# A change to a kernel

A Trainium2 kernel in raw Bass. Each change is traced through the code before it is run; then its result is given, and at the end why.

## The inputs

From the reference program:

~~~python
kernel_name = 'mk_hybrid_d1_jaxref_r4_cbfbf7'
_drawn_inputs = setup_inputs
def setup_inputs(seed: int=0):
    np.random.seed(seed)
    _w = jnp.asarray
    def _L0_attn_a_setup():
        import jax, jax.numpy as jnp
        import numpy as np
        D_MODEL = 256
        N_HEAD = 16
        SEQ = 512
        BATCH = 2
        key = jax.random.key(seed)
        x = jax.random.normal(key, (BATCH, SEQ, D_MODEL), dtype=jnp.float32)
        return {'x': x}
    _L0_attn_a_in = _L0_attn_a_setup()
    def _L0_attn_b_setup():
        import jax, jax.numpy as jnp
        import numpy as np
        B, S, D = (4, 512, 256)
        GAMMA = 1.0
        key = jax.random.key(seed)
        ks = jax.random.split(key, 9)
        scale = 1.0 / np.sqrt(D)
        return {'x': jax.random.normal(ks[0], (B, S, D), dtype=jnp.float32), 'Wq': jax.random.normal(ks[1], (D, D), dtype=jnp.float32) * scale, 'bq': jax.random.normal(ks[2], (D,), dtype=jnp.float32) * 0.01, 'Wk': jax.random.normal(ks[3], (D, D), dtype=jnp.float32) * scale, 'bk': jax.random.normal(ks[4], (D,), dtype=jnp.float32) * 0.01, 'Wv': jax.random.normal(ks[5], (D, D), dtype=jnp.float32) * scale, 'bv': jax.random.normal(ks[6], (D,), dtype=jnp.float32) * 0.01, 'Wo': jax.random.normal(ks[7], (D, D), dtype=jnp.float32) * scale, 'bo': jax.random.normal(ks[8], (D,), dtype=jnp.float32) * 0.01}
    _L0_attn_b_in = _L0_attn_b_setup()
    def _L0_ffn_setup():
        import jax, jax.numpy as jnp
        import numpy as np
        B, T, D, F_FF, E, K = (8, 512, 256, 1024, 8, 2)
        key = jax.random.key(seed)
        ks = jax.random.split(key, 6)
        s = 1.0 / np.sqrt(D)
        return {'x': jax.random.normal(ks[0], (B, T, D), jnp.float32), 'Wr': jax.random.normal(ks[1], (D, E), jnp.float32) * s, 'W1': jax.random.normal(ks[2], (E, D, F_FF), jnp.float32) * s, 'b1': jax.random.normal(ks[3], (E, F_FF), jnp.float32) * 0.01, 'W2': jax.random.normal(ks[4], (E, F_FF, D), jnp.float32) * (1.0 / np.sqrt(F_FF)), 'b2': jax.random.normal(ks[5], (E, D), jnp.float32) * 0.01}
    _L0_ffn_in = _L0_ffn_setup()
    _d = {'L0_attn_a_x': _L0_attn_a_in['x'], 'L0_attn_b_Wq': _L0_attn_b_in['Wq'], 'L0_attn_b_bq': _L0_attn_b_in['bq'], 'L0_attn_b_Wk': _L0_attn_b_in['Wk'], 'L0_attn_b_bk': _L0_attn_b_in['bk'], 'L0_attn_b_Wv': _L0_attn_b_in['Wv'], 'L0_attn_b_bv': _L0_attn_b_in['bv'], 'L0_attn_b_Wo': _L0_attn_b_in['Wo'], 'L0_attn_b_bo': _L0_attn_b_in['bo'], 'L0_ffn_Wr': _L0_ffn_in['Wr'], 'L0_ffn_W1': _L0_ffn_in['W1'], 'L0_ffn_b1': _L0_ffn_in['b1'], 'L0_ffn_W2': _L0_ffn_in['W2'], 'L0_ffn_b2': _L0_ffn_in['b2']}
    _x0 = _d['L0_attn_a_x']
    _d['L0_attn_a_x'] = jax.random.normal(jax.random.fold_in(jax.random.key(seed), 1), (2, 2048, 256), dtype=_x0.dtype)
    del _x0
    return _d
def setup_inputs(seed=0):
    import zlib
    import numpy as np
    out = dict(_drawn_inputs(seed))
    spreads = {}
    factors = {'L0_attn_b_bv': 7.633, 'L0_attn_b_bo': 8.0, 'L0_ffn_b1': 8.0, 'L0_ffn_b2': 6.736}
    for name, (base, spread) in spreads.items():
        noise = np.random.default_rng([zlib.crc32(name.encode()), seed]).standard_normal(out[name].shape)
        drawn = base * np.exp(spread * noise) if base else spread * noise
        out[name] = jnp.asarray(drawn.astype(out[name].dtype))
    for name, factor in factors.items():
        out[name] = (out[name] * factor).astype(out[name].dtype)
    return out
~~~

## The kernel

This version passes the check below. Parts that the changes do not touch are left out, as marked.

~~~python
from contextlib import ExitStack
import numpy as np
import concourse.bass as bass
from concourse import mybir
F32 = mybir.dt.float32
F32R = mybir.dt.float32r
F16 = mybir.dt.float16
U32 = mybir.dt.uint32
I32 = mybir.dt.int32
ALU = mybir.AluOpType
ACT = mybir.ActivationFunctionType
AX = mybir.AxisListType
P = 128
EPS = 1e-5
NB, S, D = 2, 2048, 256
TILES = S // P
CHUNK = 512
CHUNKS = S // CHUNK
TPC = CHUNK // P
KD = D // P
HEADS, HD = 16, 16
PAIRS = HEADS // 2
GROUPS = HEADS // 4
# ... lines 24 to 26 left out
class Program:
    def __init__(self, nc, ctx, args):
        self.nc, self.stage_sems = nc, []
        self.s_out = nc.alloc_semaphore(name="out_stored")
        self.s_x = [[nc.alloc_semaphore(name=f"x_loaded{b}_{c}") for c in range(CHUNKS)] for b in range(NB)]
# ... lines 32 to 36 left out
        sb = self.sb(ctx)
        self.x = sb("x", [P, NB * TILES, D], F32)
        self.ident = sb("ident", [P, P], F32)
        self.ident16 = sb("ident16", [P, P], F16)
        self.ones = sb("ones", [P, P], F32)
# ... lines 42 to 57 left out
    def sb(self, ctx):
        return lambda name, shape, dt: ctx.enter_context(self.nc.sbuf_tensor(name, shape, dt))
    def ps(self, ctx):
        return lambda name, shape, dt: ctx.enter_context(self.nc.psum_tensor(name, shape, dt))
    def sems(self, stage, *names):
        made = [self.nc.alloc_semaphore(name=f"{stage}_{n}") for n in names]
        self.stage_sems += made
        return made
# ... lines 66 to 69 left out
class DistanceInputs:
    def __init__(self, pr, ctx):
        sb = pr.sb(ctx)
        self.pr = pr
# ... lines 74 to 79 left out
    def load(self, sp):
        pr = self.pr
        for n, w in (("v", pr.Wv), ("o", pr.Wo), ("q", pr.Wq), ("k", pr.Wk)):
            sp.dma_start(self.raw[n], w.rearrange("(k p) n -> p k n", p=P)).then_inc(pr.s_dw, 16)
        for i, v in enumerate((pr.bq, pr.bk, pr.bv)):
            sp.dma_start(self.bias_rows[KD * i:KD * i + KD, :], v.rearrange("(k p) -> k p", p=P)).then_inc(pr.s_db, 16)
        sp.dma_start(self.bo_row, pr.bo.rearrange("(o d) -> o d", o=1)).then_inc(pr.s_db, 16)
class Norm:
    CHAIN = 11
    def __init__(self, pr, st, b):
        self.pr, self.b, self.parts = pr, b, 0
        self.s_stats, self.s_aggr, self.s_chain = pr.sems(st, f"stats{b}", f"aggr{b}", f"newton{b}")
    def stats(self, dve, t):
        dve.bn_stats(self.pr.stats[:, t, :], self.pr.x[:, self.b * TILES + t, :]).then_inc(self.s_stats, 1)
    def guess(self, dve, first=0, end=TILES):
        pr, b, self.cut = self.pr, self.b, slice(first, end)
# ... lines 96 to 101 left out
        v, y = pr.vare[:, self.cut], pr.rstd[:, b, self.cut]
        dve.tensor_scalar(v, pr.mv[:, b, self.cut, 1], EPS, None, ALU.add).then_inc(self.s_chain, 1)
# ... lines 104 to 106 left out
    def newton(self, dve, i):
        pr, done = self.pr, self.done + 3 * i
        v, y, a, c = pr.vare[:, self.cut], pr.rstd[:, self.b, self.cut], pr.newton[:, 0, self.cut], pr.newton[:, 1, self.cut]
# ... lines 110 to 125 left out
class Routing:
    def __init__(self, pr, st, b, bank):
        self.pr, self.b, self.bank = pr, b, bank
        (self.s_shift, self.s_shifts, self.s_gathered, self.s_sum, self.s_pooled, self.s_logit, self.s_logits, self.s_best,
         self.s_chosen) = pr.sems(st, f"shift{b}", f"shifts{b}", f"gathered{b}", f"sum{b}", f"pooled{b}", f"logit{b}",
                                  f"logits{b}", f"best{b}", f"chosen{b}")
    def shift(self, dve):
        pr, b = self.pr, self.b
# ... lines 134 to 138 left out
        pr, b = self.pr, self.b
# ... lines 140 to 147 left out
    def sums(self, pe):
        pe.wait_ge(self.s_gathered, TILES)
        for k in range(KD):
            mm = pe.matmul(self.bank[:, k:k + 1], self.pr.gathered[:, k * P:(k + 1) * P], self.pr.ones[:, 0:1], start=True, stop=True)
        mm.then_inc(self.s_sum, 1)
    def mean(self, dve):
        dve.wait_ge(self.s_sum, 1)
        dve.tensor_scalar(self.pr.pooled[:], self.bank[:, 0:KD], 1.0 / S, None, ALU.mult).then_inc(self.s_pooled, 1)
    def products(self, pe):
        pe.wait_ge(self.s_pooled, 1)
        pe.wait_ge(self.pr.s_wr, 16)
        for k in range(KD):
            mm = pe.matmul(self.bank[0:1, 0:E], self.pr.pooled[:, k:k + 1], self.pr.wr[:, k, :], start=(k == 0), stop=(k == KD - 1))
        mm.then_inc(self.s_logit, 1)
    def choose(self, dve):
        pr, b = self.pr, self.b
        dve.wait_ge(self.s_logit, 1)
        dve.tensor_copy(pr.logits[:], self.bank[0:1, 0:E]).then_inc(self.s_logits, 1)
# ... lines 166 to 169 left out
        dve.tensor_tensor(pr.lead[0:1, b:b + 1], pr.best[0:1, 0:1], pr.best[0:1, 1:2], ALU.subtract).then_inc(self.s_chosen, 1)
def load_batch(pr, sp, b):
    for c in range(CHUNKS):
        sp.dma_start(pr.x[:, b * TILES + c * TPC:b * TILES + (c + 1) * TPC, :],
                     pr.x_d[b, c * CHUNK:(c + 1) * CHUNK, :].rearrange("(t p) d -> p t d", p=P)).then_inc(pr.s_x[b][c], 16)
def setup(pr):
    nc = pr.nc
    s_zero, s_made = pr.sems("setup", "zero", "made")
    with ExitStack() as ctx:
        block = ctx.enter_context(nc.Block())
        @block.sync
        def _(sp):
            load_batch(pr, sp, 0)
        @block.gpsimd
        def _(pool):
            pool.memset(pr.ident[:], 0.0).then_inc(s_zero, 1)
            pool.memset(pr.ident16[:], 0.0).then_inc(s_zero, 1)
            pool.memset(pr.ones[:], 1.0).then_inc(s_made, 1)
            pool.wait_ge(s_zero, 2)
            for m in (pr.ident, pr.ident16):
                pool.affine_select(out=m[:], in_=m[:], compare_op=ALU.not_equal, fill=1.0, base=0,
                                   pattern=[[-1, P]], channel_multiplier=1).then_inc(s_made, 1)
def head_attention(pr, distance_inputs):
    nc, x = pr.nc, pr.x
    GH = 4
    GD = GH * HD
    NG = NB * GROUPS
    with ExitStack() as ctx:
        sb, ps = pr.sb(ctx), pr.ps(ctx)
        values = sb("a_values", [P, 2, TILES, GH, 32], F32)
# ... lines 200 to 206 stand in the diff
        rden = sb("a_rden", [P, TPC, GH], F32)
        onorm = sb("a_onorm", [P, TPC, GH, HD], F32)
        scores = ps("a_scores", [P, 2 * SR, CHUNK], F32)
        spare = ps("a_out", [P, 2, CHUNK], F32)
        first_norm = Norm(pr, "a", 0)
# ... lines 212 to 220 stand in the diff
                  "first": [(0, 0, CHUNK, (0, 1), (0, 0))],
                  "pair": [(1, P, 3 * P, (0, 1), (0, 0)), (3, 3 * P, P, (0, 1), (3 * P, 3 * P))],
                  "last": [(2, 2 * P, 2 * P, (0, 0), (0, 2 * P))]}
        UNITS = {"full": 2, "first": 2, "pair": 2, "last": 1}
        TRIANGLES = {"first": [(0, 4)], "pair": [(0, 4), (3, 4)], "last": [(0, 2)]}
        steps, output_end = [], []
        for G, c in outputs:
            steps += [(G, c, "full", kt) for kt in range(TPC * c)]
            steps += [(G, c, kind, TPC * c) for kind in ("first", "pair", "last")]
            output_end.append(len(steps))
        GS = len(steps) // NG
        units = [(n, i) for n, (G, c, kind, kt) in enumerate(steps) for i in range(UNITS[kind])]
        first_unit = [units.index((n, 0)) for n in range(len(steps))] + [len(units)]
        masks_by, masks = [], 0
        for G, c, kind, kt in steps:
            masks += UNITS[kind] * len(TRIANGLES.get(kind, ()))
            masks_by.append(masks)
        done = CHUNKS * GROUPS
        STATS_AT = {done + 1: range(TILES // 2), done + 3: range(TILES // 2, TILES)}
# ... lines 240 to 257 stand in the diff
                    dve.wait_ge(pr.s_x[0][c], 16)
                    for t in range(TPC * c, TPC * (c + 1)):
                        first_norm.stats(dve, t)
                def split(job):
                    G, cc = divmod(job, CHUNKS)
                    b, g = divmod(G, GROUPS)
                    if cc == 0 and G >= 2:
                        dve.wait_ge(s_pv, output_end[CHUNKS * (G - 1) - 1])
                    for t in range(TPC * cc, TPC * (cc + 1)):
                        dve.tensor_scalar(values[:, G % 2, t, :, 0:HD],
                                          x[:, b * TILES + t, GD * g:GD * (g + 1)].rearrange("p (h e) -> p h e", h=GH),
# ... lines 269 to 304 stand in the diff
                place(1)
                split(2)
                split(3)
                for i, (G, c) in enumerate(outputs):
                    b, g = divmod(G, GROUPS)
                    if G + 1 < NG and c >= 2:
                        jobs = [CHUNKS * (G + 1) + 2 * (c - 2) + i for i in range(2)]
                        for job in jobs:
                            split(job)
                        for job in jobs:
                            place(job)
                    if i == 1:
                        place(2)
                        place(3)
                    if i == CHUNKS + 1:
                        for s_chunk in pr.s_x[1]:
                            dve.wait_ge(s_chunk, 16)
                        second_norm.whole(dve)
                    if i in STATS_AT:
                        dve.wait_ge(s_added, CHUNKS * GROUPS)
                        for t in STATS_AT[i]:
                            next_norm.stats(dve, t)
# ... lines 327 to 331 left out
                    dve.wait_ge(s_pv, output_end[i])
                    dve.tensor_copy(osb[:, i % 2, :], spare[:, i % 2, :]).then_inc(s_ocopy, 1)
                    dve.wait_ge(s_oturn, i + 1)
                    o = spare[:, i % 2, :].rearrange("p (t j e) -> p t j e", t=TPC, j=GH)
                    dve.reciprocal(rden[:], o[:, :, :, HD]).then_inc(s_rden, 1)
                    dve.wait_ge(s_rden, i + 1)
                    dve.tensor_tensor(onorm[:], o[:, :, :, 0:HD], rden[:].unsqueeze(3).to_broadcast([P, TPC, GH, HD]),
                                      ALU.mult).then_inc(s_onorm, 1)
                    dve.wait_ge(s_onorm, i + 1)
                    xv = x[:, b * TILES + c * TPC:b * TILES + (c + 1) * TPC, GD * g:GD * (g + 1)]\
                        .rearrange("p t (j e) -> p t j e", j=GH)
                    dve.tensor_tensor(xv, xv, onorm[:], ALU.add).then_inc(s_added, 1)
                    if i == MEAN_AT:
                        routing.mean(dve)
                    if i == CHOOSE_AT:
                        routing.choose(dve)
            @block.scalar
            def _(act):
                for u in range(len(units)):
                    act.wait_ge(s_scores, u + 1)
                    if u >= UR:
                        act.wait_ge(s_pv, units[u - UR][0] + 1)
                    act.activation(probs[:, u % UR], scores[:, 2 * (u % SR):2 * (u % SR) + 2, :], ACT.Exp, scale=HD ** -0.5)\
# ... lines 355 to 374 stand in the diff
                            blocks = probs[:, u % UR].rearrange("p h (q n) -> p (h q) n", n=P)
                            for first, apart in TRIANGLES[kind]:
# ... lines 377 to 384 stand in the diff
                routed = []
# ... lines 386 to 411 stand in the diff
                    pe.wait_ge(s_ocopy, i + 1)
                    for t in range(TPC):
                        mm = pe.transpose(spare[:, i % 2, t * P:(t + 1) * P], osb[:, i % 2, t * P:(t + 1) * P], pr.ident[:])
                    mm.then_inc(s_oturn, 1)
                    turns[1] += 1
                def products(n):
                    G, c, kind, kt = steps[n]
                    i = CHUNKS * G + c
                    if kt == 0 and kind in ("full", "first"):
                        spare_free()
                    pe.wait_ge(s_exp, first_unit[n + 1])
                    pe.wait_ge(s_mask, masks_by[n])
                    for tile, skip, w, unit_of, col_of in pieces[kind]:
                        for j in range(GH):
                            u, col = first_unit[n] + unit_of[j // 2], col_of[j // 2]
                            mm = pe.matmul(spare[32 * j:32 * j + 32, i % 2, skip:skip + w], values[:, G % 2, kt + tile, j, :],
# ... lines 428 to 442 stand in the diff
                        for tile, skip, w, unit_of, col_of in pieces[kind]:
                            q0, k0 = c * CHUNK + skip, (kt + tile) * P
                            for a in range(2):
                                if first_unit[n] + unit_of[a] != u:
                                    continue
                                for h in range(2):
                                    head = slice(64 * h, 64 * h + 64)
                                    mm = pe.matmul(scores[:, 2 * (u % SR) + h, col_of[a]:col_of[a] + w], fixed[head, G % 2, a, k0:k0 + P],
                                                   moving[head, G % 2, a, q0:q0 + w], start=True, stop=True)
                        mm.then_inc(s_scores, 1)
                    if n >= LAG:
                        products(n - LAG)
                    if turned_outputs < len(outputs) and n == output_end[turned_outputs] + LAG + 1:
                        turn_out(turned_outputs)
                        turned_outputs += 1
                    if turned_outputs and n == output_end[turned_outputs - 1] + LAG + 2:
                        if turned_outputs - 1 == MEAN_AT:
                            spare_free()
                            routing.sums(pe)
                            routed.append(routing.s_pooled)
                        if turned_outputs - 1 == CHOOSE_AT:
                            spare_free()
# ... lines 465 to 477 stand in the diff
                    turn_out(i)
class NormedColumns:
    RING = 4
    def __init__(self, pr, st, sb, banks, second=None):
        self.pr, self.banks, self.second = pr, banks, second
        self.xn = sb(f"{st}_xn", [P, self.RING, D], F32)
        self.hi = sb(f"{st}_xhi", [P, KD, S], F32R)
        self.lo = sb(f"{st}_xlo", [P, KD, S], F32R)
        self.s_xn, self.s_turn, self.s_hi, self.s_lo = pr.sems(st, "xn", "turn", "xhi", "xlo")
    def bank(self, use):
        bank = self.second if self.second is not None and use == 1 else self.banks[use % len(self.banks)]
        return bank.rearrange("p (k n) -> p k n", k=KD)
    def norm(self, dve, use, b, pair):
        if use >= self.RING // 2:
            dve.wait_ge(self.s_turn, use - self.RING // 2 + 1)
        for i in range(2):
            t = 2 * pair + i
            dve.tensor_scalar(self.xn[:, (2 * use + i) % self.RING, :], self.pr.x[:, b * TILES + t, :],
                              self.pr.mv[:, b, t, 0:1], self.pr.rstd[:, b, t:t + 1], ALU.subtract, ALU.mult)\
               .then_inc(self.s_xn, 1)
    def turn(self, pe, use):
        n = len(self.banks)
        if use >= n and not (use == 1 and self.second is not None):
            pe.wait_ge(self.s_lo, use - n + 1)
        pe.wait_ge(self.s_xn, 2 * use + 2)
        for i in range(2):
            for k in range(KD):
                mm = pe.transpose(self.bank(use)[:, k, i * P:(i + 1) * P],
                                  self.xn[:, (2 * use + i) % self.RING, k * P:(k + 1) * P], self.pr.ident[:])
        mm.then_inc(self.s_turn, 1)
    def high(self, act, use, pair):
        act.wait_ge(self.s_turn, use + 1)
        act.activation(self.hi[:, :, 2 * P * pair:2 * P * (pair + 1)], self.bank(use), ACT.Copy).then_inc(self.s_hi, 1)
    def low(self, dve, use, pair):
        dve.wait_ge(self.s_hi, use + 1)
        cols = slice(2 * P * pair, 2 * P * (pair + 1))
        dve.tensor_tensor(self.lo[:, :, cols], self.bank(use), self.hi[:, :, cols].bitcast(F32), ALU.subtract)\
           .then_inc(self.s_lo, 1)
# ... lines 516 to 519 left out
def add_columns(pr, st, turn_bank, b=0, scale=None):
    s_turned, s_added = pr.sems(st, "result_turned", "result_added")
    def tensor(pe, c, half, result, s_result):
        n = c * (TPC // 2) + half
# ... lines 524 to 531 left out
    def vector(dve, c, half):
        n = c * (TPC // 2) + half
        dve.wait_ge(s_turned, n + 1)
        xv = pr.x[:, b * TILES + c * TPC + 2 * half:b * TILES + c * TPC + 2 * half + 2, :]
        turned = turn_bank[:].rearrange("p (t d) -> p t d", t=2)
        if scale is None:
            dve.tensor_tensor(xv, xv, turned, ALU.add).then_inc(s_added, 1)
        else:
            for t in range(2):
                add = dve.scalar_tensor_tensor(out=xv[:, t], in0=turned[:, t], scalar=scale[:, c % 2, 2 * half + t:2 * half + t + 1],
# ... lines 542 to 544 left out
def mixture(pr, layer, last_layer):
    nc = pr.nc
    st = f"f{layer}"
    with ExitStack() as ctx:
        sb, ps = pr.sb(ctx), pr.ps(ctx)
# ... lines 550 to 569 left out
        side = ps(f"{st}_side", [P, CHUNK], F32)
        cols = NormedColumns(pr, st, sb, [side[:]], second=misc[:])
        norms = {b: Norm(pr, st, b) for b in range(NB)}
        routing = Routing(pr, st, 1, side)
        s_tanh, s_gate, s_spread, s_gates, s_b2w, s_bturn, s_bcol = pr.sems(
            st, "tanh", "gate", "spread", "gates", "b2w", "bturn", "bcol")
        s_braw, s_wh, s_wl, s_h, s_gelu, s_hh, s_hl, s_used, s_y = pr.sems(
            st, "braw", "wh", "wl", "h", "gelu", "hh", "hl", "used", "y")
        s_raw = pr.sems(st, *[f"raw{w}_{e}_{half}" for e in range(TOPK) for half in range(2) for w in (1, 2)])
        add_tensor, add_vector, s_rturned, s_added = add_columns(pr, st, misc)
        CS = TOPK * FT
        BS = CHUNKS * CS
        steps = [(q, c, e, j) for q in range(NB) for c in range(CHUNKS) for e in range(TOPK) for j in range(FT)]
# ... lines 583 to 590 left out
        def beside(n):
            q, at = divmod(n, BS)
            work = []
            c, a = divmod(at, CS)
            last_batch = q == NB - 1
            if not (last_batch and c == CHUNKS - 1):
                first = {7: 0, 10: 1}
                pair = lambda i: (q, 2 * (c + 1) + i) if c < CHUNKS - 1 else (q + 1, i)
                for f, i in first.items():
# ... lines 600 to 623 left out
        before = [("norm", (0, 0)), ("norm", (0, 1)), ("turn", (0, 0)), ("turn", (0, 1)), ("low", (0, 0)), ("low", (0, 1)),
                  ("tanh", 0), ("gate", 0), ("spread", 0), ("gates", 0), ("turn_biases", 0), ("biases", 0)]
        before += [("weights", (0, i)) for i in range(AHEAD)]
        with nc.Block() as block:
            @block.sync
            def _(sp):
                for q in range(NB):
                    if q == 1:
                        sp.wait_ge(routing.s_chosen, 2)
                    chosen = [sp.value_load(pr.best_i[0:1, q, e:e + 1], min_val=0, max_val=E - 1) for e in range(TOPK)]
                    if q >= 1:
                        sp.wait_ge(s_bturn, q)
                    for e, n in enumerate(chosen):
                        o = TOPK * FT + KD * e
                        sp.dma_start(brow[FT * e:FT * e + FT, :], pr.b1[bass.ds(n, 1)].rearrange("o (j p) -> (o j) p", p=P)).then_inc(s_braw, 16)
                        sp.dma_start(brow[o:o + KD, :], pr.b2[bass.ds(n, 1)].rearrange("o (k p) -> (o k) p", p=P)).then_inc(s_braw, 16)
                    for e, n in enumerate(chosen):
                        for half in range(2):
                            units = slice(half * F // 2, (half + 1) * F // 2)
                            if q >= 1:
                                sp.wait_ge(s_wl, WP * (q - 1) + 8 * e + 4 * half + 4)
                            sp.dma_start(raw1[:, e, :, units], pr.W1[bass.ds(n, 1), :, units].rearrange("o (k p) f -> p (o k) f", p=P))\
                              .then_inc(s_raw[4 * e + 2 * half], 16)
                            sp.dma_start(raw2[:, e, half * FT // 2:(half + 1) * FT // 2, :],
                                         pr.W2[bass.ds(n, 1), units, :].rearrange("o (j p) d -> p (o j) d", p=P))\
                              .then_inc(s_raw[4 * e + 2 * half + 1], 16)
                if last_layer:
                    for chunk in range(NB * CHUNKS):
                        b, c = divmod(chunk, CHUNKS)
                        sp.wait_ge(s_added, (TPC // 2) * (chunk + 1))
                        sp.dma_start(pr.out_d[b, c * CHUNK:(c + 1) * CHUNK, :].rearrange("(t p) d -> p t d", p=P),
                                     pr.x[:, chunk * TPC:(chunk + 1) * TPC, :]).then_inc(pr.s_out, 16)
                    sp.wait_ge(pr.s_out, 16 * NB * CHUNKS)
            @block.tensor
            def _(pe):
# ... lines 659 to 664 left out
                def do(kind, what):
# ... lines 666 to 670 left out
                    if kind == "sums":
                        pe.wait_ge(cols.s_lo, use[0])
# ... lines 673 to 677 left out
                    elif kind == "spread":
                        pe.wait_ge(s_gate, what + 1)
                        pe.wait_ge(cols.s_lo, use[0])
                        side_free()
                        pe.matmul(side[:, 0:TOPK], pr.ones[0:1, :], gate[0:1, 4:4 + TOPK], start=True, stop=True).then_inc(s_spread, 1)
                        side_reads.append((s_gates, what + 1))
                    elif kind == "turn_biases":
                        pe.wait_ge(s_braw, 4 * 16 * (what + 1))
                        pe.wait_ge(cols.s_lo, use[0])
                        side_free()
                        pe.transpose(side[:, 0:BR], brow[:], pr.ident[0:BR, 0:BR]).then_inc(s_bturn, 1)
                        side_reads.append((s_bcol, what + 1))
                def up(n):
# ... lines 691 to 693 left out
                    if e == 0 and j == 0:
                        pe.wait_ge(cols.s_lo, (TILES // 2) * q + 2 * (c + 1))
                    if n >= 2:
                        pe.wait_ge(s_gelu, n - 1)
                    for k in range(KD):
                        mm = split_product(pe, hps[:, n % 2, :], w1h[:, e, k, j * P:(j + 1) * P], w1l[:, e, k, j * P:(j + 1) * P],
                                           cols.hi[:, k, c * CHUNK:(c + 1) * CHUNK], cols.lo[:, k, c * CHUNK:(c + 1) * CHUNK],
                                           k == 0, k == KD - 1)
                    mm.then_inc(s_h, 1)
                def down(n):
                    q, c, e, j = steps[n]
                    chunk = CHUNKS * q + c
# ... lines 706 to 717 left out
                for n in range(len(steps) + LAG):
# ... lines 719 to 722 left out
                    chunk, at = divmod(n, CS)
                    if 1 <= chunk < NB * CHUNKS and at in (4, 6):
# ... lines 725 to 728 left out
                for half in range(2):
                    add_tensor(pe, NB * CHUNKS - 1, half, ysb, s_y)
            @block.scalar
            def _(act):
                use = [0]
                def do(kind, what):
# ... lines 735 to 744 left out
                    elif kind == "weights":
                        q, i = what
                        arrived, (raw, hi, lo) = part(i)
                        act.wait_ge(arrived, 16 * (q + 1))
                        if q >= 1:
                            last = (q - 1) * BS + (CHUNKS - 1) * CS + FT * (i // 8) + 2 * (i % 8 // 2) + 2
                            act.wait_ge((s_h, s_used)[i % 2], last)
                        act.activation(hi, raw, ACT.Copy).then_inc(s_wh, 1)
# ... lines 753 to 765 left out
            def _(dve):
                normed, lows = [0], [0]
                def do(kind, what):
# ... lines 769 to 792 left out
                    elif kind == "gates":
                        q = what
                        dve.wait_ge(s_spread, q + 1)
                        dve.tensor_copy(gates[:, q, :], side[:, 0:TOPK]).then_inc(s_gates, 1)
                    elif kind == "biases":
                        q = what
                        dve.wait_ge(s_bturn, q + 1)
                        dve.tensor_copy(bcol[:, q, :], side[:, 0:BR]).then_inc(s_bcol, 1)
# ... lines 801 to 807 left out
                    elif kind == "weights":
                        q, i = what
                        arrived, (raw, hi, lo) = part(i)
                        dve.wait_ge(s_wh, WP * q + i + 1)
                        dve.tensor_tensor(lo, raw, hi.bitcast(F32), ALU.subtract).then_inc(s_wl, 1)
                def result(chunk):
                    q = chunk // CHUNKS
                    dve.wait_ge(s_used, (chunk + 1) * CS)
                    dve.wait_ge(s_b2w, 2 * (q + 1))
                    if chunk >= 1:
                        dve.wait_ge(s_rturned, (TPC // 2) * chunk)
# ... lines 819 to 823 left out
                for n, (q, c, e, j) in enumerate(steps):
# ... lines 825 to 829 left out
                    dve.scalar_tensor_tensor(out=hl[:, n % HR, :], in0=gel[:, n % HR, :], scalar=gates[:, q, e:e + 1],
                                             in1=hh[:, n % HR, :].bitcast(F32), op0=ALU.mult, op1=ALU.subtract).then_inc(s_hl, 1)
                    chunk, at = divmod(n, CS)
# ... lines 833 to 838 left out
                result(NB * CHUNKS - 1)
                for half in range(2):
                    add_vector(dve, NB * CHUNKS - 1, half)
class DistanceWeights:
    def __init__(self, pr, ctx, inputs):
        nc = pr.nc
        sb = pr.sb(ctx)
        self.hi, self.lo, self.sums, self.squares = {}, {}, inputs.sums, inputs.squares
        for name in ("q", "k", "vo"):
            self.hi[name] = sb(f"w{name}_hi", [P, KD, D], F32R)
            self.lo[name] = sb(f"w{name}_lo", [P, KD, D], F32R)
        s_vturn, s_vcol, s_vo, s_bvo, s_vo32, s_hi, s_lo, s_bias = pr.sems(
            "dw", "vturn", "vcol", "vo", "bvo", "vo32", "hi", "lo", "bias")
        (s_wide,) = pr.sems("dw", "wide")
        with ExitStack() as tmp:
# ... lines 854 to 861 left out
            s_cols, s_bias_b = pr.sems("dw", "cols", "bias_b")
            block = tmp.enter_context(nc.Block())
            @block.tensor
            def _(pe):
# ... lines 866 to 881 left out
                pe.matmul(bias[:], pr.ones[0:1, :], inputs.bo_row, start=False, stop=True).then_inc(s_bvo, 1)
            @block.vector
            def _(dve):
# ... lines 885 to 887 left out
                for k in range(KD):
                    dve.tensor_scalar(bv_wide[:, k, :], pr.ones[:], pr.bias_b[:, 2, k:k + 1], None, ALU.mult).then_inc(s_wide, 1)
# ... lines 890 to 892 left out
                for i, n in enumerate(("q", "k", "vo")):
# ... lines 894 to 897 left out
                    dve.tensor_copy(self.hi[n][:], raw[n]).then_inc(s_hi, 1)
                    dve.wait_ge(s_hi, i + 1)
                    dve.tensor_tensor(self.lo[n][:], raw[n], self.hi[n][:].bitcast(F32), ALU.subtract).then_inc(s_lo, 1)
                dve.wait_ge(s_bvo, 1)
                dve.tensor_copy(pr.bvo[:], bias[:]).then_inc(s_bias, 1)
def distance_attention(pr, w):
    nc, x = pr.nc, pr.x
    NG = NB * CHUNKS
    STEPS = NG * TILES
    LAG = 3
    with ExitStack() as ctx:
        sb, ps = pr.sb(ctx), pr.ps(ctx)
        XR, QR, DR, R = 4, 3, 2, 3
        xn = sb("d_xn", [P, 2 * KD, D], F32)
# ... lines 912 to 926 left out
        rden = sb("d_rden", [P, 2, TPC], F32)
# ... lines 928 to 933 left out
        (s_xn, s_turn, s_xhi, s_xlo, s_xb, s_v, s_vhi, s_vlo, s_p, s_hi, s_sq, s_lo, s_sqsum, s_len, s_lenc) = pr.sems(
            "d", "xn", "turn", "xhi", "xlo", "xb", "v", "vhi", "vlo", "p", "hi", "sq", "lo", "sqsum", "len", "lenc")
        (s_qk, s_dist, s_score, s_p32, s_phi, s_plo, s_acc, s_pv, s_den, s_rden, s_y, s_rturned, s_added) = pr.sems(
            "d", "qk", "dist", "score", "prob", "probhi", "problo", "acc", "pv", "den", "rden", "y", "rturned", "added")
# ... lines 938 to 943 left out
        AT = {0: [("lengths", 1), ("project", 2, 0)],
              1: [("values", 1), ("project", 2, 1), ("norm", 4)],
              2: [("values", 2), ("lengths", 2), ("project", 3, 0), ("norm", 5)],
              3: [("turn", 4), ("project", 3, 1)],
              4: [("turn", 5), ("lengths", 3), ("norm", 6)],
              5: [("values", 3), ("project", 4, 0), ("norm", 7)],
              6: [("turn", 6), ("project", 4, 1)],
              7: [("turn", 7), ("lengths", 4)],
              8: [("values", 4), ("project", 5, 0)],
              9: [("values", 5), ("project", 5, 1)],
              10: [("values", 6), ("lengths", 5), ("project", 6, 0)],
              11: [("values", 7), ("project", 6, 1)],
# ... lines 956 to 968 left out
              54: [("values", 8), ("project", 8, 1), ("norm", 13)],
              55: [("lengths", 8), ("project", 9, 0)],
              56: [("values", 9), ("project", 9, 1)],
              57: [("turn", 12), ("lengths", 9), ("project", 10, 0)],
              58: [("values", 10), ("project", 10, 1), ("norm", 14)],
              59: [("turn", 13), ("lengths", 10), ("project", 11, 0)],
              60: [("values", 11), ("project", 11, 1), ("norm", 15)],
              61: [("turn", 14), ("lengths", 11), ("project", 12, 0)],
              62: [("values", 12), ("project", 12, 1)],
              63: [("turn", 15), ("lengths", 12)],
              64: [("values", 13), ("project", 13, 0)],
              65: [("values", 14), ("project", 13, 1)],
              66: [("values", 15), ("lengths", 13)],
# ... lines 982 to 990 left out
        def turn_bank(kind, p):
            return {("turn", 1): banks[:, 0, :], ("turn", 2): banks[:, 1, :], ("values", 0): banks[:, 1, :]}.get((kind, p), turns[:])
        def pair_cols(p):
            return slice((p % XR) * 2 * P, (p % XR + 1) * 2 * P)
        def project_out(i, m):
            kind, g = tasks[i]
            if kind == "k":
                c = g % CHUNKS
# ... lines 999 to 1003 left out
        def step(n):
            chunk, kt = divmod(n, TILES)
            return chunk, kt, chunk // CHUNKS, chunk % CHUNKS == 0
        def summed(n):
            return (TILES - 1) * (n // TILES) + max(n % TILES, 1)
        with nc.Block() as block:
            @block.tensor
            def _(pe):
# ... lines 1012 to 1016 left out
                def turn(p):
                    bank = turn_bank("turn", p)
                    if p not in (1, 2):
                        free(turn_read)
                        turn_read.append((s_xlo, p + 1))
                    pe.wait_ge(s_xn, 2 * p + 2)
                    out = bank.rearrange("p (k n) -> p k n", k=KD)
                    for i in range(2):
                        for k in range(KD):
                            mm = pe.transpose(out[:, k, i * P:(i + 1) * P], xn[:, (2 * p + i) % 4, k * P:(k + 1) * P], pr.ident[:])
                    mm.then_inc(s_turn, 1)
                def values(p):
                    bank = turn_bank("values", p)
# ... lines 1030 to 1035 left out
                    for t in range(2):
                        first = (p % XR) * 2 * P + t * P
                        for k in range(KD):
                            mm = split_product(pe, bank[:, t * D:(t + 1) * D], xhi[:, k, first:first + P], xlo[:, k, first:first + P],
                                               w.hi["vo"][:, k, :], w.lo["vo"][:, k, :], k == 0, k == KD - 1)
                    mm.then_inc(s_v, 1)
                def project(i, m):
# ... lines 1043 to 1046 left out
                    elif i >= 2:
                        pe.wait_ge(s_lo, KD * (i - 1) + m + 1)
                    first = (2 * g % XR) * 2 * P
                    for k in range(KD):
                        mm = split_product(pe, outs[:, BANKS[i] + m, :], w.hi[kind][:, k, m * P:(m + 1) * P],
                                           w.lo[kind][:, k, m * P:(m + 1) * P], xhi[:, k, first:first + CHUNK],
                                           xlo[:, k, first:first + CHUNK], k == 0, k == KD - 1)
                    mm.then_inc(s_p, 1)
                def lengths(i):
# ... lines 1056 to 1059 left out
                    if kind == "q":
                        mm = pe.matmul(misc[:], pr.ones[:], square(i)[:, 0, :], start=True, stop=True)
                    else:
                        for t in range(TPC):
                            mm = pe.matmul(misc[:, t:t + 1], square(i)[:, 0, t * P:(t + 1) * P], pr.ones[:, 0:1], start=True, stop=True)
                    mm.then_inc(s_len, 1)
                def scores(n):
# ... lines 1067 to 1073 left out
                    if kt == 0:
                        pe.wait_ge(s_lo, KD * (task["q", chunk] + 1))
                    if first and kt % TPC == 0:
                        pe.wait_ge(s_lo, KD * (task["k", chunk + kt // TPC] + 1))
# ... lines 1078 to 1082 left out
                def weighted(n):
# ... lines 1084 to 1086 left out
                    elif kt == 0:
                        pe.wait_ge(s_lo, KD * ({0: 0, 1: 6, 2: 7, 4: 13, 5: 14, 6: 15}[chunk] + 1))
# ... lines 1089 to 1096 left out
                    mm.then_inc(s_pv, 1)
# ... lines 1098 to 1149 left out
            def _(act):
# ... lines 1151 to 1159 left out
                def project_high(i, m):
# ... lines 1161 to 1164 left out
                    act.activation(project_out(i, m)[0], outs[:, BANKS[i] + m, :], ACT.Identity, bias=bias).then_inc(s_hi, 1)
# ... lines 1166 to 1174 left out
                def result(chunk):
                    act.wait_ge(s_pv, TILES * (chunk + 1))
# ... lines 1177 to 1190 left out
                for n in range(STEPS):
                    chunk, kt, b, first = step(n)
                    act.wait_ge(s_dist, n + 1)
                    if first and kt % TPC == 0:
                        act.wait_ge(s_lenc, task["k", chunk + kt // TPC] + 1)
# ... lines 1196 to 1209 left out
            def _(pool):
                added = [0]
                def add_bias(p):
                    for t in (2 * p, 2 * p + 1):
                        pool.wait_ge(s_xn, t + 1)
# ... lines 1215 to 1249 left out
            def _(dve):
                def norm(p):
# ... lines 1252 to 1254 left out
                    for t in (2 * p, 2 * p + 1):
                        dve.tensor_scalar(xn[:, t % 4, :], x[:, t, :], pr.mv[:, b, t % TILES, 0:1], pr.rstd[:, b, t % TILES:t % TILES + 1],
                                          ALU.subtract, ALU.mult).then_inc(s_xn, 1)
                def low(p):
                    dve.wait_ge(s_xhi, p + 1)
                    dve.tensor_tensor(xlo[:, :, pair_cols(p)], turn_bank("turn", p).rearrange("p (k n) -> p k n", k=KD),
                                      xhi[:, :, pair_cols(p)].bitcast(F32), ALU.subtract).then_inc(s_xlo, 1)
                def values_low(p):
                    dve.wait_ge(s_vhi, p + 1)
                    t = 2 * (p % (TILES // 2))
                    dve.tensor_tensor(vlo[:, t:t + 2, :], turn_bank("values", p).rearrange("p (t d) -> p t d", t=2),
                                      vhi[:, t:t + 2, :].bitcast(F32), ALU.subtract).then_inc(s_vlo, 1)
                def project_low(i, m):
                    kind, g = tasks[i]
                    j = KD * i + m
                    dve.wait_ge(s_hi, j + 1)
                    dve.wait_ge(s_sq, j + 1)
                    hi, lo = project_out(i, m)
                    dve.scalar_tensor_tensor(out=lo, in0=outs[:, BANKS[i] + m, :], scalar=pr.bias_b[:, 0 if kind == "q" else 1, m:m + 1],
                                             in1=hi.bitcast(F32), op0=ALU.add, op1=ALU.subtract).then_inc(s_lo, 1)
                def read_lengths(i):
# ... lines 1276 to 1279 left out
                    else:
                        b, c = divmod(g, CHUNKS)
                        dve.tensor_scalar(nksq[:, b, c * TPC:(c + 1) * TPC], misc[:, 0:TPC], -1.0, None, ALU.mult).then_inc(s_lenc, 1)
                def halves(n):
                    dve.wait_ge(s_p32, n + 1)
                    if n >= R:
                        dve.wait_ge(s_pv, n - R + 1)
# ... lines 1287 to 1290 left out
                def denominators(chunk):
                    dve.wait_ge(s_den, chunk + 1)
                    dve.reciprocal(rden[:, chunk % 2, :], misc[:, 0:TPC]).then_inc(s_rden, 1)
# ... lines 1294 to 1318 left out
                for n in range(STEPS + 2):
# ... lines 1320 to 1342 left out
                    if 12 <= at < 12 + TILES // 2:
                        if at == 12:
                            dve.wait_ge(s_added, 2 * CHUNKS)
# ... lines 1346 to 1366 left out
        pr = Program(nc, ctx, args)
# ... lines 1368 to 1377 left out
        mixture(pr, 1, last_layer=True)
# ... lines 1379 to 1394 left out
~~~

## The check

Each version is built for the chip and then run in the instruction-level simulator with its race detector on. The run must end, and the outputs must be finite and agree with the reference within bounds. A version can fail by a data race, a semaphore race, a deadlock, NaN or inf, wrong values, a read of memory that it has not written, or a refusal by the build. The simulator fills memory that was never written with NaN and refuses most reads of bytes that still belong to an earlier tile.

## Change 1, to the kernel above

~~~diff
--- before.py
+++ after.py
@@ -200,7 +200,6 @@
         moving = sb("a_moving", [P, 2, GH // 2, S], F16)
         fixed = sb("a_fixed", [P, 2, GH // 2, S], F16)
         split_m = sb("a_split_m", [P, 2, TPC, GH, 2, 2, HD], F16)
-        split_f = sb("a_split_f", [P, 2, TPC, GH, 2, 2, HD], F16)
         UR, SR = 8, 3
         probs = sb("a_probs", [P, UR, 2, CHUNK], F32)
         osb = sb("a_osb", [P, 2, CHUNK], F32)
@@ -212,9 +211,9 @@
         second_norm = Norm(pr, "a2", 1)
         next_norm = Norm(pr, "a3", 0)
         routing = Routing(pr, "a", 0, spare[:, 1, :])
-        (s_ones, s_xn, s_hi, s_lo_m, s_lo_f, s_tmov, s_tfix, s_emov, s_efix, s_scores, s_exp, s_mask, s_pv, s_ocopy,
+        (s_ones, s_xn, s_hi, s_lo, s_tmov, s_emov, s_efix, s_scores, s_exp, s_mask, s_pv, s_ocopy,
          s_oturn, s_rden, s_onorm, s_added) = pr.sems(
-            "a", "ones", "xn", "hi", "lo_m", "lo_f", "tmov", "tfix", "emov", "efix", "scores", "exp", "mask", "pv",
+            "a", "ones", "xn", "hi", "lo", "tmov", "emov", "efix", "scores", "exp", "mask", "pv",
             "ocopy", "oturn", "rden", "onorm", "added")
         outputs = [(G, c) for G in range(NG) for c in range(CHUNKS)]
         pieces = {"full": [(0, 0, CHUNK, (0, 1), (0, 0))],
@@ -240,18 +239,25 @@
         NORM_AT = done + 5
         GATHER_AT = {done + 7: range(TILES // 2), done + 9: range(TILES // 2, TILES)}
         MEAN_AT, CHOOSE_AT = done + 9, done + 11
-        def turned(job, side):
-            G, cc = divmod(job, CHUNKS)
-            bank = side if job == 0 else 0 if cc >= 2 else 1
-            return spare[:, bank, :].bitcast(F16)
-        TURN_AT = {15: (0, 0), 17: (0, 1), 19: (1, 0), 21: (1, 1), 27: (2, 0), 29: (2, 1), 31: (3, 0), 33: (3, 1)}
-        FIRST_TURN_AT = {6: (2, 0), 7: (2, 1), 8: (3, 0), 9: (3, 1)}
+        def turned(job):
+            return spare[:, 0 if job == 0 or job % CHUNKS >= 2 else 1, :].bitcast(F16)
+        TURN_AT = {15: 0, 19: 1, 27: 2, 31: 3}
+        FIRST_TURN_AT = {6: 2, 8: 3}
+        SWAPPED = {0: 0, 1: 2, 2: 1, 3: 3}
         with nc.Block() as block:
             @block.sync
             def _(sp):
                 load_batch(pr, sp, 1)
                 sp.dma_start(pr.wr[:], pr.Wr.rearrange("(k p) e -> p k e", p=P)).then_inc(pr.s_wr, 16)
                 distance_inputs.load(sp)
+                for job in range(CHUNKS * NG):
+                    G, cc = divmod(job, CHUNKS)
+                    cut = slice(cc * CHUNK, (cc + 1) * CHUNK)
+                    sp.wait_ge(s_emov, job + 1)
+                    for h in range(2):
+                        for to, of in SWAPPED.items():
+                            a, b = 4 * HD * h + HD * to, 4 * HD * h + HD * of
+                            sp.dma_start(fixed[a:a + HD, G % 2, :, cut], moving[b:b + HD, G % 2, :, cut]).then_inc(s_efix, 16)
             @block.vector
             def _(dve):
                 def statistics(c):
@@ -269,36 +275,24 @@
                                           pr.mv[:, b, t, 0:1], pr.rstd[:, b, t:t + 1], ALU.subtract, ALU.mult).then_inc(s_xn, 1)
                     if job >= 2:
                         dve.wait_ge(s_tmov, job - 1)
-                        dve.wait_ge(s_tfix, job - 1)
                     dve.wait_ge(s_xn, TPC * (job + 1))
                     v = values[:, G % 2, TPC * cc:TPC * (cc + 1), :, 0:HD].rearrange("p t h e -> p (t h) e")
                     twice = v.unsqueeze(2).to_broadcast([P, TPC * GH, 2, HD])
                     m = split_m[:, job % 2].rearrange("p t h i j e -> p (t h) i j e")
-                    f = split_f[:, job % 2].rearrange("p t h i j e -> p (t h) i j e")
-                    dve.tensor_copy(f[:, :, 0, :, :], twice).then_inc(s_hi, 1)
                     dve.tensor_copy(m[:, :, :, 0, :], twice).then_inc(s_hi, 1)
-                    dve.wait_ge(s_hi, 2 * job + 2)
-                    dve.tensor_tensor(m[:, :, :, 1, :], twice, m[:, :, :, 0, :], ALU.subtract).then_inc(s_lo_m, 1)
-                def place_moving(job):
+                    dve.wait_ge(s_hi, job + 1)
+                    dve.tensor_tensor(m[:, :, :, 1, :], twice, m[:, :, :, 0, :], ALU.subtract).then_inc(s_lo, 1)
+                def place(job):
                     G, cc = divmod(job, CHUNKS)
                     cut = slice(cc * CHUNK, (cc + 1) * CHUNK)
                     dve.wait_ge(s_tmov, job + 1)
-                    dve.tensor_copy(moving[:, G % 2, :, cut], turned(job, 0).rearrange("p (r n) -> p r n", r=GH // 2)).then_inc(s_emov, 1)
-                def place_fixed(job):
-                    G, cc = divmod(job, CHUNKS)
-                    cut = slice(cc * CHUNK, (cc + 1) * CHUNK)
-                    dve.wait_ge(s_tfix, job + 1)
-                    dve.tensor_copy(fixed[:, G % 2, :, cut], turned(job, 1).rearrange("p (r n) -> p r n", r=GH // 2)).then_inc(s_efix, 1)
-                def place(job):
-                    place_moving(job)
-                    place_fixed(job)
+                    dve.tensor_copy(moving[:, G % 2, :, cut], turned(job).rearrange("p (r n) -> p r n", r=GH // 2)).then_inc(s_emov, 1)
                 statistics(0)
                 first_norm.rest(dve, 0, TPC)
                 split(0)
                 statistics(1)
-                place_moving(0)
+                place(0)
                 statistics(2)
-                place_fixed(0)
                 statistics(3)
                 first_norm.rest(dve, TPC, TILES)
                 split(1)
@@ -355,20 +349,8 @@
                        .then_inc(s_exp, 1)
             @block.gpsimd
             def _(pool):
-                def split_low(job):
-                    G, cc = divmod(job, CHUNKS)
-                    pool.wait_ge(s_hi, 2 * job + 2)
-                    v = values[:, G % 2, TPC * cc:TPC * (cc + 1), :, 0:HD].rearrange("p t h e -> p (t h) e")
-                    f = split_f[:, job % 2].rearrange("p t h i j e -> p (t h) i j e")
-                    pool.tensor_tensor(f[:, :, 1, :, :], v.unsqueeze(2).to_broadcast([P, TPC * GH, 2, HD]), f[:, :, 0, :, :],
-                                       ALU.subtract).then_inc(s_lo_f, 1)
-                split_low(0)
                 pool.memset(values[:, :, :, :, HD:32].rearrange("p s t h e -> p (s t h) e"), 1.0).then_inc(s_ones, 1)
                 for n, (G, c, kind, kt) in enumerate(steps):
-                    if n == 2:
-                        split_low(1)
-                    if n in (3, 4):
-                        split_low(n - 1)
                     if kind in TRIANGLES:
                         for u in range(first_unit[n], first_unit[n + 1]):
                             pool.wait_ge(s_exp, u + 1)
@@ -377,8 +359,6 @@
                                 tri = blocks[:, first::apart, :]
                                 pool.affine_select(out=tri, in_=tri, compare_op=ALU.is_ge, fill=0.0, base=0,
                                                    pattern=[[0, tri.shape[1]], [1, P]], channel_multiplier=-1).then_inc(s_mask, 1)
-                    if n % GS + 1 in TURN_AT and TURN_AT[n % GS + 1][1] == 0 and G + 1 < NG:
-                        split_low(CHUNKS * (G + 1) + TURN_AT[n % GS + 1][0])
             @block.tensor
             def _(pe):
                 turns = [0, 0]
@@ -386,26 +366,20 @@
                 def spare_free():
                     sides, outs = turns
                     if sides:
-                        pe.wait_ge(s_emov, (sides + 1) // 2)
-                        pe.wait_ge(s_efix, sides // 2)
+                        pe.wait_ge(s_emov, sides)
                     if outs:
                         pe.wait_ge(s_added, outs)
                     for s_read in routed:
                         pe.wait_ge(s_read, 1)
                     routed.clear()
-                def turn(job, side):
+                def turn(job):
                     spare_free()
-                    if side == 0:
-                        pe.wait_ge(s_lo_m, job + 1)
-                    else:
-                        pe.wait_ge(s_lo_f, job + 1)
-                    split, turned_job = ((split_m, s_tmov), (split_f, s_tfix))[side]
+                    pe.wait_ge(s_lo, job + 1)
                     for t in range(TPC):
                         for r in range(GH // 2):
-                            mm = pe.transpose(turned(job, side)[:, (r * TPC + t) * P:(r * TPC + t + 1) * P],
-                                              split[:, job % 2, t, 2 * r:2 * r + 2].rearrange("p a i j e -> p (a i j e)"),
-                                              pr.ident16[:])
-                    mm.then_inc(turned_job, 1)
+                            mm = pe.transpose(turned(job)[:, (r * TPC + t) * P:(r * TPC + t + 1) * P],
+                                              split_m[:, job % 2, t, 2 * r:2 * r + 2].rearrange("p a i j e -> p (a i j e)"), pr.ident16[:])
+                    mm.then_inc(s_tmov, 1)
                     turns[0] += 1
                 def turn_out(i):
                     spare_free()
@@ -428,15 +402,14 @@
                                            probs[:, u % UR, j % 2, col:col + w], start=(kt == 0 and kind in ("full", "first")),
                                            stop=(kind == "last"), skip_group_check=True)
                     mm.then_inc(s_pv, 1)
-                turn(0, 0)
-                turn(0, 1)
+                turn(0)
                 pe.wait_ge(s_ones, 1)
                 turned_outputs = 0
                 LAG = 2
                 for n, (G, c, kind, kt) in enumerate(steps):
                     if kt == 0 and kind in ("full", "first"):
                         pe.wait_ge(s_emov, CHUNKS * G + c + 1)
-                        pe.wait_ge(s_efix, CHUNKS * G + c + 1)
+                        pe.wait_ge(s_efix, 2 * len(SWAPPED) * 16 * (CHUNKS * G + c + 1))
                     for u in range(first_unit[n], first_unit[n + 1]):
                         if u >= SR:
                             pe.wait_ge(s_exp, u - SR + 1)
@@ -465,13 +438,11 @@
                             routing.products(pe)
                             routed.append(routing.s_logits)
                     if n == output_end[0] - 1:
-                        turn(1, 0)
-                        turn(1, 1)
+                        turn(1)
                     if G == 0 and n in FIRST_TURN_AT:
-                        turn(*FIRST_TURN_AT[n])
+                        turn(FIRST_TURN_AT[n])
                     if n % GS in TURN_AT and G + 1 < NG:
-                        job, side = TURN_AT[n % GS]
-                        turn(CHUNKS * (G + 1) + job, side)
+                        turn(CHUNKS * (G + 1) + TURN_AT[n % GS])
                 for n in range(len(steps) - LAG, len(steps)):
                     products(n)
                 for i in range(turned_outputs, len(outputs)):
~~~

### Trace

1. The hunks in order.
- `split_f` goes, which frees SBUF.
- `s_lo_m`/`s_lo_f` become `s_lo`, and `s_tfix` goes.
- `turned(job)` picks a `spare` bank by job alone. `TURN_AT` and `FIRST_TURN_AT` name one turn per job. `SWAPPED` is new.
- The sync queue gains, for 32 jobs, a wait on `s_emov` and 8 DMAs from `moving` to `fixed`, each adding 16 to `s_efix`.
- `split` drops the fixed copy and the `s_tfix` wait, and waits `s_hi` at `job + 1`. `place` copies only `moving`.
- GpSimd loses `split_low`.
- `spare_free` waits `s_emov` for `sides`. `turn` has one side.
- The scores wait on `s_efix` becomes `2 * len(SWAPPED) * 16 * (CHUNKS * G + c + 1)`, which is 128 per job.
- The turn calls shrink to match.

2. Are the copied rows right? In `split_m` a head's 64 columns are (i, j, e): j=0 is hi and j=1 is lo, for both i. After the transpose, the 16-row blocks of `moving` are hi, lo, hi, lo. The removed `split_f` had i=0 as hi, hi and i=1 as lo, lo. `SWAPPED` sends of 0 to 0, 2 to 1, 1 to 2 and 3 to 3, giving hi, hi, lo, lo. For h=0 and 1, `a` takes 0, 16, 32, 48 and then 64 to 112, so all 128 partitions are written. The values match.

3. Operand legality. Each DMA is SBUF to SBUF, F16 to F16, shape [16, 2, 512], issued from sync. There is no cast, and dim 0 alone carries the partitions. Each increment is 16. No objection arises.

4. Split chain. `s_hi` now rises once per job, so `dve.wait_ge(s_hi, job + 1)` matches. `s_lo` rises once, and `turn` waits `job + 1`. Reuse of slot `job % 2` is held by `s_tmov >= job - 1`, meaning the transposes of job-2 are done. The GpSimd reads of `values` are gone along with their buffer, so the lost `s_tfix` wait protected nothing that remains. The ones memset touches columns HD:32 and the split touches 0:HD.

5. PSUM banks. With CHUNKS = 4, steps per output are 3, 7, 11, 15, so output ends are 3, 10, 21, 36. Job 0 turns in bank 0 before any product. Job 1 at n=2 uses bank 1 while output 0 accumulates in bank 0. Job 2 at n=6 uses bank 0: `turn_out(0)` is issued earlier in that same n (3 + LAG + 1 = 6), and `spare_free` then waits `s_added >= 1`. Jobs 4 and 5 at n=15, 19 use bank 1, after `turn_out(1)` at 13, while output 2 fills bank 0. Jobs 6 and 7 at 27, 31 use bank 0, after `turn_out(2)` at 24. Successive turns are separated by `s_emov >= sides`. This holds.

6. Does anything wait in a circle? Vector does place(0), split(1), place(1), split(2), split(3). split(3) wants `s_tmov >= 2`, which turn(1) at n=2 gives. TensorE at n=8 wants `s_emov >= 3`; vector gives that with place(2) at i=1, needing turn(2) from n=6. place(3) follows turn(3). Sync waits only for `s_emov`, which advances without later DMAs until TensorE's chunk starts. No cycle appears.

7. Reuse of `fixed[G % 2]` and `moving[G % 2]`. The first split of G >= 2 waits `s_pv` at `output_end[CHUNKS * (G - 1) - 1]`, the end of group G-2. place follows it, and the DMA waits for place through `s_emov`. So overwriting is ordered after the old scores. The older DMA's read of `moving` is ordered only through TensorE's `s_efix` wait, so the exactness of that wait matters.

8. Is the `s_efix` wait exact? All 32 jobs share the one semaphore. Job 0: TensorE waits 128 at n=0, and turn(1) comes later on the same engine at n=2, so only job 0's DMAs can have been issued. Job 1: the wait for 256 stands at n=3, before turn(2) at n=6. Exact also.

9. Job 2: its wait is `s_efix >= 384` at n=10. turn(3) was issued at n=8, before it. Vector runs `place(2)` and `place(3)` back to back at i=1, so `s_emov` can reach 4 without TensorE passing n=10. Sync then passes `wait_ge(s_emov, 4)` and issues job 3's 8 DMAs with nothing waiting for job 2's to finish. Up to 512 is now reachable, and 384 can be met by some of job 3's increments while one of job 2's is missing.

10. Does the shared sync queue close it? The Trainium skill's page on DMA says completion is not FIFO per issuing engine, and that two DMAs in flight sharing one semaphore can let a wait pass before the earlier data has landed. Sync's wait on `s_emov` concerns vector's copy, not an earlier DMA. TensorE's `s_emov` wait at n=10 does not cover the DMA writes either. Nothing closes it.

11. Middle and last groups are wider. Job 4 is waited for at n=36 with 640, while turns 4 to 7 were issued at n=15, 19, 27, 31, so increments up to 1024 may arrive by then. The last job, 31, waits for 4096, the total, and is exact. Were the early pass to occur, scores would read `fixed` beside a DMA write, a data race following from the same cause.

12. Other uses of shared DMA semaphores differ where they are printed: `s_x` has one semaphore per chunk, `s_raw` one per piece, and `s_braw`'s second round starts after `s_bturn`. The waits on `s_dw` are left out.

13. Weighing: layout, banks, slots and progress hold. The one fault is the cumulative `s_efix` wait from job 2 on, which different DMAs' increments can meet. That is a semaphore race first, with the unordered read of `fixed` as its consequence. The forecast is failure by a semaphore race; the remaining doubt is whether the check takes same-queue DMAs as ordered.

Verdict before the run: it fails with a semaphore race (chance of passing: 18 in 100).

### Result

The version failed with a semaphore race.

~~~text
SemaphoreRace: PE (I-3475) waits for semaphore $138 a_efix >= 384, which can be met by SP (I-116) (incremented it to 272), SP (I-117) (incremented it to 288), SP (I-118) (incremented it to 304), SP (I-119) (incremented it to 320), SP (I-120) (incremented it to 336), SP (I-121) (incremented it to 352), SP (I-122) (incremented it to 368), SP (I-123) (incremented it to 384) and also by SP (I-119) (incremented it to 320), SP (I-120) (incremented it to 336), SP (I-121) (incremented it to 352), SP (I-122) (incremented it to 368), SP (I-123) (incremented it to 384), SP (I-125) (incremented it to 400), SP (I-126) (incremented it to 416), SP (I-127) (incremented it to 432): on hardware the wait may pass after either.
~~~

## Trying a fix

Step 9 found this fault: TensorE's wait for 384 counts job 2 (SP I-116 to I-123), but job 3's I-125 to I-127 may replace I-116 to I-118. Sync must await each job's total before the next; one wait in its loop covers every later job and group.

~~~diff
--- before.py
+++ after.py
@@ -255,4 +255,6 @@
                     cut = slice(cc * CHUNK, (cc + 1) * CHUNK)
                     sp.wait_ge(s_emov, job + 1)
+                    if job:
+                        sp.wait_ge(s_efix, 2 * len(SWAPPED) * 16 * job)
                     for h in range(2):
                         for to, of in SWAPPED.items():
~~~

At job j all 128 * j earlier increments have landed before the next eight DMAs are issued. Each later increment is thus ordered after those TensorE counts, and sync's own wait is exact. The new wait needs only DMAs already issued, so it adds no cycle, buffer or semaphore. Reuse of `moving` and `fixed` then rests on sound waits. What remains is a hidden second fault, perhaps in left-out lines or in how small partition-moving DMAs are handled. Chance of passing: 88 in 100.

The patched version passed the check.

The run confirms that waiting for each job's full total before the next job's DMAs ends the semaphore race; the patched version was not run on a chip. It cures the fault and keeps the DMA swap. It gives up overlap between successive jobs' DMAs. "Sync must await each job's total" is too strong: separate semaphores for jobs that can be in flight together, each waited for at its own count, would also let each count name its job.

## Why change 1 failed

The deciding rule, in the Trainium skill's DMA page, is that DMA completion is not FIFO per issuing engine, so a shared count that falls short of all the increments in flight does not say which DMA landed where the increments that it leaves out are ordered neither after the wait nor after the increments that it counts. Before the change, `s_efix` rose by 1 from vector's own copies, which run in queue order, so its count named the finished jobs.

A chip is exposed: the skill page records stale reads on trn2 from a shared semaphore. This kernel was not run there.

The trace in hindsight. Steps 9 and 10 decided the case and hold. Step 13's doubt, whether same-queue DMAs count as ordered, is settled for this wait: the checker does not order their increments of `s_efix`. The layout, bank and progress checks in steps 2, 5 and 6 are borne out by the patched version, which passes with those lines unchanged, apart from the wait added on sync. Step 11's read of `fixed` beside a DMA write is the same fault's consequence; the patched version closes it, because TensorE's count can then be met only by the jobs it names. Step 12 left the waits on `s_dw` open, as they are left out.

To carry over. When a copy on one compute engine is replaced by DMAs adding to one running semaphore, check for each wait whether a later group's increments are ordered neither after that wait nor after the increments that it counts. If so, the count does not show that the earlier group landed, even from one issuing queue. In the patched version a later job's DMAs may still be issued before TensorE's wait passes, but only after the increments that it counts have arrived.
